# A change to a kernel

A Trainium2 kernel in Tile for eight cores. Each change is traced through the code before it is run; then its result is given, and at the end why.

## The inputs

From the reference program:

~~~python
kernel_name = 'mk_audio_tower_d1_tok_audfeat2048_r4_b63ad5'
~~~

The reference program's inputs, by name, type and shape, before any split over the cores:

~~~text
x: bfloat16 [128, 375, 64]
L0_tok_W: bfloat16 [1024, 512]
L0_tok_b: bfloat16 [512]
L0_tok_g1: bfloat16 [1024]
L0_tok_b1: bfloat16 [1024]
L0_tok_g2: bfloat16 [512]
L0_tok_b2: bfloat16 [512]
L0_attn_Wq: bfloat16 [512, 16, 128]
L0_attn_Wk: bfloat16 [512, 4, 128]
L0_attn_Wv: bfloat16 [512, 4, 128]
L0_attn_Wo: bfloat16 [2048, 512]
L0_ffn_gate_w: bfloat16 [512, 8]
L0_ffn_w1: bfloat16 [8, 512, 448]
L0_ffn_w2: bfloat16 [8, 448, 512]
L0_ffn_w3: bfloat16 [8, 512, 448]
L0_ffn_sw1: bfloat16 [512, 448]
L0_ffn_sw2: bfloat16 [448, 512]
L0_ffn_sw3: bfloat16 [512, 448]
L0_ffn_expert_bias: bfloat16 [8]
~~~

## The kernel

This version passes the check below.

~~~python
from concourse import mybir
import concourse.bass as bass
from concourse.masks import make_identity
from concourse.replica_groups import get_cc_xor_peer_info
F32 = mybir.dt.float32
F32R = mybir.dt.float32r
BF = mybir.dt.bfloat16
ACT = mybir.ActivationFunctionType
ALU = mybir.AluOpType
AX = mybir.AxisListType
NB = 16
NP = 23
NT = NB * NP
TS = [(0, 128), (128, 128), (256, 112)]
H, G, D = 16, 4, 128
E, HID = 8, 448
KB = 1024
EW = 3584 + 2048
def input_shard_spec():
    return {"x": (("core_a", "core_b", "hbm"), None, None)}
def kernel(tc, ins, outs):
    nc = tc.nc
    out = outs[0]
    x = ins["x"]
    with tc.sbuf_pool(name="wexp", bufs=1) as o1, tc.sbuf_pool(name="ovB", bufs=1) as ob, \
         tc.sbuf_pool(name="ovC", bufs=1) as oc, \
         tc.sbuf_pool(name="wts", bufs=1) as wp, tc.sbuf_pool(name="act", bufs=1) as ap, \
         tc.sbuf_pool(name="tmp", bufs=2) as tp:
        nc.scalar.preload_act_table_set("natural_log_exp_and_others")
        xt = [o1.tile([128, 1024], BF, name=f"xt{i}", offset=2 * KB * i) for i in range(3)]
        wtok = o1.tile([128, 8, 512], BF, name="wtok", offset=6 * KB)
        wr = o1.tile([128, 8, 512], F32R, name="wr", offset=14 * KB)
        xT = o1.tile([128, 8, NT], F32R, name="xT", offset=30 * KB)
        qs = [nc.sync, nc.scalar]
        n = 0
        for b in range(NB):
            t0 = b * NP
            while t0 < (b + 1) * NP:
                i = t0 // 128
                t1 = min((b + 1) * NP, (i + 1) * 128)
                p0 = t0 - b * NP
                src = x[b, p0 * 16:(p0 + t1 - t0) * 16, :].rearrange("(p i) f -> p (i f)", i=16)
                qs[n % 2].dma_start(out=xt[i][t0 - i * 128:t1 - i * 128, :], in_=src)
                n += 1
                t0 = t1
            if b == 5:
                vecs = wp.tile([16, 128], BF, name="vecs")
                nc.sync.dma_start(out=vecs[0:8, :], in_=ins["L0_tok_g1"].rearrange("(k p) -> k p", p=128))
                nc.scalar.dma_start(out=vecs[8:16, :], in_=ins["L0_tok_b1"].rearrange("(k p) -> k p", p=128))
        wsrc = ins["L0_tok_W"].rearrange("(k p) h -> p k h", p=128)
        for j in range(4):
            qs[j % 2].dma_start(out=wtok[:, 2 * j:2 * j + 2, :], in_=wsrc[:, 2 * j:2 * j + 2, :])
        bc = o1.tile([128, 3, 512], BF, name="bc", offset=42 * KB)
        for j, nm in enumerate(["L0_tok_b", "L0_tok_g2", "L0_tok_b2"]):
            nc.gpsimd.dma_start(out=bc[:, j, :], in_=ins[nm][:].partition_broadcast(128))
        ebias = wp.tile([128, 8], BF, name="ebias")
        nc.gpsimd.dma_start(out=ebias[:], in_=ins["L0_ffn_expert_bias"][:].partition_broadcast(128))
        wk = ob.tile([128, 4, 512], BF, name="wk", offset=0)
        nc.sync.dma_start(out=wk[:], in_=ins["L0_attn_Wk"].rearrange("(k p) h d -> p k (h d)", p=128))
        wv = ob.tile([128, 4, 512], BF, name="wv", offset=4 * KB)
        nc.sync.dma_start(out=wv[:], in_=ins["L0_attn_Wv"].rearrange("(k p) h d -> p k (h d)", p=128))
        wq = [oc.tile([128, 4, 512], BF, name=f"wq{g}", offset=4 * g * KB) for g in range(G)]
        qsrc = ins["L0_attn_Wq"].rearrange("(k p) h d -> p k (h d)", p=128)
        for g in range(G):
            nc.sync.dma_start(out=wq[g][:], in_=qsrc[:, :, g * 512:(g + 1) * 512])
        wo = [ob.tile([128, 4, 512], BF, name=f"wo{g}", offset=(8 + 4 * g) * KB) for g in range(G)]
        osrc = ins["L0_attn_Wo"].rearrange("(h p) c -> p h c", p=128)
        for g in range(G):
            nc.sync.dma_start(out=wo[g][:], in_=osrc[:, 4 * g:4 * g + 4, :])
        wg = wp.tile([128, 4, 8], BF, name="wg")
        nc.sync.dma_start(out=wg[:], in_=ins["L0_ffn_gate_w"].rearrange("(k p) e -> p k e", p=128))
        def load_ffn(t, s1, s3, s2):
            a = t[:, 0:3584].rearrange("p (k c) -> p k c", k=4)
            c = t[:, 3584:EW].rearrange("p (k c) -> p k c", k=4)
            s1 = s1.rearrange("(k p) h -> p k h", p=128)
            s3 = s3.rearrange("(k p) h -> p k h", p=128)
            nc.sync.dma_start(out=a[:, :, 0:384], in_=s1[:, :, 0:384])
            nc.sync.dma_start(out=a[:, :, 512:896], in_=s3[:, :, 0:384])
            nc.sync.dma_start(out=a[:, :, 384:448], in_=s3[:, :, 384:448])
            nc.sync.dma_start(out=a[:, :, 448:512], in_=s1[:, :, 384:448])
            nc.sync.dma_start(out=c[:, 0:3, :], in_=s2[0:384, :].rearrange("(k p) c -> p k c", p=128))
            nc.sync.dma_start(out=c[0:64, 3, :], in_=s2[384:448, :])
        wsh = wp.tile([128, EW], BF, name="wsh")
        load_ffn(wsh[:], ins["L0_ffn_sw1"], ins["L0_ffn_sw3"], ins["L0_ffn_sw2"])
        ident = wp.tile([128, 128], BF, name="ident")
        make_identity(nc, ident[:])
        identF = wp.tile([128, 128], F32, name="identF")
        nc.gpsimd.tensor_copy(identF[:], ident[:])
        ones = wp.tile([128, 128], BF, name="ones")
        nc.vector.memset(ones[:], 1.0)
        eps6 = wp.tile([128, 1], F32, name="eps6")
        nc.vector.memset(eps6[:], 1e-6)
        eps5 = wp.tile([128, 1], F32, name="eps5")
        nc.vector.memset(eps5[:], 1e-5)
        lnsc = wp.tile([128, 1], F32, name="lnsc")
        nc.vector.memset(lnsc[:], -0.5 * 4.852030263919617)
        iota8 = wp.tile([128, 3, 8], F32, name="iota8")
        nc.gpsimd.iota(iota8[:], pattern=[[0, 3], [1, 8]], base=0, channel_multiplier=0,
                       allow_small_or_imprecise_dtypes=True)
        wgr = wp.tile([128, 4, 8], F32R, name="wgr")
        def rstd_of(var, eps, P, nm):
            r = tp.tile([128, 1], F32, name="rs_" + nm, tag="rstd", bufs=6)
            nc.scalar.activation(r[:P], var, ACT.Ln, bias=eps[:P])
            nc.scalar.activation(r[:P], r[:P], ACT.Exp, scale=-0.5)
            return r
        def stats(src_chunks, P):
            nch = len(src_chunks)
            st = tp.tile([128, nch, 6], F32, name="st", tag=f"st{nch}", bufs=3)
            for j, s in enumerate(src_chunks):
                nc.vector.bn_stats(st[:P, j, :], s)
            mv = tp.tile([128, 2], F32, name="mv", tag="mv", bufs=6)
            nc.vector.bn_aggr(mv[:P], st[:P])
            return mv
        def neg_mean_rstd(mv, r, P):
            nb = tp.tile([128, 1], F32, name="nb", tag="nb", bufs=4)
            nc.vector.tensor_scalar(nb[:P], mv[:P, 0:1], r[:P], -1.0, ALU.mult, ALU.mult)
            return nb
        h1 = [ap.tile([128, 512], F32, name=f"h1_{i}") for i in range(3)]
        OC = 16 * KB
        xqT = oc.tile([128, 4, NT], BF, name="xqT", offset=OC)
        xqP = oc.tile([128, 4, NB, 32], BF, name="xqP", offset=OC + 3 * KB)
        kT = oc.tile([128, G, NT], BF, name="kT", offset=OC + 7 * KB)
        vt = oc.tile([128, 4, 512], BF, name="vt", offset=OC + 10 * KB)
        prob = [oc.tile([92, NB, 32], BF, name=f"prob{g}", offset=OC + (14 + g) * KB) for g in range(G)]
        oT = oc.tile([128, H, NT], BF, name="oT", offset=OC + 18 * KB)
        for g in range(G):
            nc.gpsimd.memset(prob[g][:], 0.0)
        nc.gpsimd.memset(xqP[:], 0.0)
        gb = wp.tile([128, 16], F32, name="gb")
        b1b = o1.tile([128, 8, 128], BF, name="b1b", offset=45 * KB)
        cb = o1.tile([128, 512], F32, name="cb", offset=47 * KB)
        cs = o1.tile([128, 512], F32, name="cs", offset=49 * KB)
        onesr = wp.tile([128, 128], F32R, name="onesr")
        nc.vector.tensor_copy(onesr[:], ones[:])
        with tc.psum_pool(name="ps1", bufs=2) as pp:
            pv_ = pp.tile([128, 16], BF, name="pvec", tag="tr")
            nc.tensor.transpose(pv_[:], vecs[:], ident[0:16, 0:16])
            nc.vector.tensor_copy(gb[:], pv_[:])
            nc.gpsimd.tensor_copy(b1b[:], gb[:, 8:16].unsqueeze(2).to_broadcast([128, 8, 128]))
            for i, (t0, P) in enumerate(TS):
                for q in range(2):
                    ptr = pp.tile([128, 4, 128], BF, name="ptr", tag="tr")
                    for k in range(4):
                        nc.tensor.transpose(ptr[:, k, :P], xt[i][:P, (4 * q + k) * 128:(4 * q + k + 1) * 128], ident[:P, :P])
                    if q:
                        nc.scalar.copy(xT[:, 4:8, t0:t0 + P], ptr[:, :, :P])
                    else:
                        nc.vector.tensor_copy(xT[:, 0:4, t0:t0 + P], ptr[:, :, :P])
            for k in range(8):
                if k % 2:
                    nc.scalar.activation(wr[:, k, :], wtok[:, k, :], ACT.Copy, scale=gb[:, k:k + 1])
                else:
                    nc.vector.tensor_scalar_mul(wr[:, k, :], wtok[:, k, :], gb[:, k:k + 1])
            mva, ra, na = [], [], []
            for i, (t0, P) in enumerate(TS):
                mv = stats([xt[i][:P, 0:512], xt[i][:P, 512:1024]], P)
                ra.append(rstd_of(mv[:P, 1:2], eps6, P, "a"))
                nm = tp.tile([128, 1], F32, name="nma", tag="nma", bufs=3)
                nc.vector.tensor_scalar_mul(nm[:P], mv[:P, 0:1], -1.0)
                na.append(nm)
            pw = []
            pb1 = pp.tile([128, 512], F32, name="pb1", tag="cst", bufs=2)
            for k in range(8):
                nc.tensor.matmul(pb1[:], b1b[:, k, :], wtok[:, k, :], start=(k == 0), stop=(k == 7))
            nc.vector.tensor_add(cb[:], pb1[:], bc[:, 0, :])
            for i, (t0, P) in enumerate(TS):
                ps = pp.tile([128, 512], F32, name="ps", tag="mm", bufs=3)
                for k in range(8):
                    nc.tensor.matmul(ps[:P], xT[:, k, t0:t0 + P], wr[:, k, :], start=(k == 0), stop=(k == 7))
                pw.append(ps)
                if i == 0:
                    pcs = pp.tile([128, 512], F32, name="pcs", tag="cst", bufs=2)
                    for k in range(8):
                        nc.tensor.matmul(pcs[:], onesr[:], wr[:, k, :], start=(k == 0), stop=(k == 7))
                    nc.scalar.copy(cs[:], pcs[:])
            hs, rs, ms = [], [], []
            for i, (t0, P) in enumerate(TS):
                hh = o1.tile([128, 512], F32, name=f"hh{i}", offset=(51 + 2 * i) * KB)
                nc.vector.scalar_tensor_tensor(hh[:P], cs[:P], na[i][:P], pw[i][:P], ALU.mult, ALU.add)
                nc.vector.scalar_tensor_tensor(hh[:P], hh[:P], ra[i][:P], cb[:P], ALU.mult, ALU.add)
                mv = stats([hh[:P]], P)
                rs.append(rstd_of(mv[:P, 1:2], eps6, P, "b"))
                ms.append(mv)
                hs.append(hh)
            xqs = []
            for i, (t0, P) in enumerate(TS):
                hh = hs[i]
                nc.vector.scalar_tensor_tensor(hh[:P], hh[:P], ms[i][:P, 0:1], bc[:P, 1, :], ALU.subtract, ALU.mult)
                nc.vector.scalar_tensor_tensor(h1[i][:P], hh[:P], rs[i][:P], bc[:P, 2, :], ALU.mult, ALU.add)
                mv = stats([h1[i][:P]], P)
                r = rstd_of(mv[:P, 1:2], eps5, P, "c")
                nb = neg_mean_rstd(mv, r, P)
                xq = o1.tile([128, 512], BF, name=f"xq{i}", offset=(57 + i) * KB)
                nc.scalar.activation(xq[:P], h1[i][:P], ACT.Identity, bias=nb[:P], scale=r[:P])
                xqs.append(xq)
                pt2 = pp.tile([128, 4, 128], BF, name="pt2", tag="tr")
                for k in range(4):
                    nc.tensor.transpose(pt2[:, k, :P], xq[:P, k * 128:(k + 1) * 128], ident[:P, :P])
                nc.scalar.copy(xqT[:, :, t0:t0 + P], pt2[:, :, :P])
        wx = o1.tile([128, E, EW], BF, name="wx", offset=0)
        for e in (6, 7, 0, 1, 2, 3, 4, 5):
            load_ffn(wx[:, e, :], ins["L0_ffn_w1"][e], ins["L0_ffn_w3"][e], ins["L0_ffn_w2"][e])
        with tc.psum_pool(name="ps2", bufs=1) as pp:
            def mm_bank():
                return pp.tile([128, 512], F32, name="mmb", tag="mm", bufs=5)
            nc.gpsimd.tensor_copy(xqP[:, :, :, 0:NP], xqT[:].rearrange("p k (b t) -> p k b t", t=NP))
            ks = []
            for g in range(G):
                pk = mm_bank()
                for k in range(4):
                    nc.tensor.matmul(pk[:, :NT], wk[:, k, g * 128:(g + 1) * 128], xqT[:, k, :NT],
                                     start=(k == 0), stop=(k == 3))
                kr = tp.tile([128, NT], BF, name="kr", tag="kr", bufs=2)
                nc.vector.tensor_copy(kr[:], pk[:, :NT])
                ksq = tp.tile([128, NT], BF, name="ksq", tag="ksq", bufs=2)
                nc.scalar.activation(ksq[:], pk[:, :NT], ACT.Square)
                ks.append((kr, ksq))
                pks = mm_bank()
                nc.tensor.matmul(pks[:, :NT], ones[:], ksq[:], start=True, stop=True)
                rk = tp.tile([128, NT], F32, name="rk", tag="rk", bufs=2)
                nc.scalar.activation(rk[:], pks[:, :NT], ACT.Ln, bias=eps6[:], scale=1.0 / 128)
                nc.scalar.activation(rk[:], rk[:], ACT.Exp, scale=-0.5)
                nc.vector.tensor_mul(kT[:, g, :], kr[:], rk[:])
            def emit_v(bb):
                pvv = mm_bank()
                for k in range(4):
                    nc.tensor.matmul(pvv[:], xqP[:, k, 4 * bb:4 * bb + 4, :], wv[:, k, :], start=(k == 0), stop=(k == 3))
                nc.scalar.copy(vt[:, bb, :], pvv[:])
            st_ = {}
            def emit_q(g):
                qT = tp.tile([128, NB, 4, NP], BF, name="qT", tag="qT")
                qsq = tp.tile([128, NB, 4, NP], BF, name="qsq", tag="qsq")
                for hh_ in range(4):
                    pq = mm_bank()
                    for k in range(4):
                        nc.tensor.matmul(pq[:, :NT], wq[g][:, k, hh_ * 128:(hh_ + 1) * 128], xqT[:, k, :NT],
                                         start=(k == 0), stop=(k == 3))
                    pqv = pq[:, :NT].rearrange("p (b t) -> p b t", t=NP)
                    if hh_ == 0:
                        nc.vector.tensor_copy(qT[:, :, hh_, :], pqv)
                    else:
                        nc.scalar.copy(qT[:, :, hh_, :], pqv)
                nc.vector.tensor_mul(qsq[:], qT[:], qT[:])
                st_["q", g] = (qT, qsq)
            def emit_s(g):
                qT, qsq = st_["q", g]
                pS = pp.tile([92, 512], F32, name="pS", tag="S", bufs=2)
                S = pS[:, 0:NT].rearrange("p (b t) -> p b t", t=NP)
                pr = pS[:, NT:NT + NB]
                for b in range(NB):
                    nc.tensor.matmul(S[:, b, :], qT[:, b], kT[:, g, b * NP:(b + 1) * NP],
                                     start=True, stop=True)
                for b in range(NB):
                    nc.tensor.matmul(pr[:, b:b + 1], qsq[:, b], ones[:, 0:1], start=True, stop=True)
                rq = tp.tile([92, NB], F32, name="rq", tag="rq")
                nc.scalar.activation(rq[:], pr, ACT.Ln, bias=eps6[:92], scale=1.0 / 128)
                nc.scalar.activation(rq[:], rq[:], ACT.Exp, bias=lnsc[:92], scale=-0.5)
                mx = tp.tile([92, NB], F32, name="mx", tag="mx")
                nc.vector.reduce_max(mx[:], S, axis=AX.X)
                sc = tp.tile([92, NB, NP], F32, name="sc", tag="sc")
                nc.vector.tensor_sub(sc[:], S, mx[:].unsqueeze(2).to_broadcast([92, NB, NP]))
                nc.vector.tensor_mul(sc[:], sc[:], rq[:].unsqueeze(2).to_broadcast([92, NB, NP]))
                nc.scalar.activation(sc[:], sc[:], ACT.Exp)
                st_["s", g] = sc
            def emit_p(g):
                sc = st_["s", g]
                sm = tp.tile([92, NB], F32, name="sm", tag="sm")
                nc.vector.reduce_sum(sm[:], sc[:], axis=AX.X)
                nc.vector.reciprocal(sm[:], sm[:])
                nc.vector.tensor_mul(prob[g][:, :, 0:NP], sc[:], sm[:].unsqueeze(2).to_broadcast([92, NB, NP]))
            def emit_t(g):
                pT = pp.tile([128, 4, 92], BF, name="pT", tag="pT")
                for bb in range(4):
                    nc.tensor.transpose(pT[:, bb, :], prob[g][:, 4 * bb:4 * bb + 4, :], ident[:92, :92])
                PT = tp.tile([128, 4, 92], BF, name="PT", tag="PT")
                nc.vector.tensor_copy(PT[:], pT[:])
                st_["t", g] = PT
            def emit_pv(g):
                PT = st_["t", g]
                for j in range(4):
                    po = mm_bank()
                    for bb in range(4):
                        nc.tensor.matmul(po[:, bb * 92:(bb + 1) * 92],
                                         vt[32 * j:32 * j + NP, bb, g * 128:(g + 1) * 128],
                                         PT[32 * j:32 * j + NP, bb, :], start=True, stop=True)
                    dst = oT[:, 4 * g:4 * g + 4, :].rearrange("p h (bb j t) -> p j bb h t", j=4, t=NP)[:, j]
                    src = po[:, :NT].rearrange("p (bb h t) -> p bb h t", h=4, t=NP)
                    if j % 2:
                        nc.scalar.copy(dst, src)
                    else:
                        nc.vector.tensor_copy(dst, src)
            emit_q(0)
            emit_v(0)
            emit_v(1)
            emit_s(0)
            emit_q(1)
            emit_v(2)
            emit_v(3)
            emit_s(1)
            emit_p(0)
            emit_q(2)
            emit_t(0)
            emit_s(2)
            emit_p(1)
            emit_pv(0)
            emit_q(3)
            emit_t(1)
            emit_s(3)
            emit_p(2)
            emit_pv(1)
            emit_t(2)
            emit_p(3)
            emit_pv(2)
            emit_t(3)
            emit_pv(3)
        h2 = h1
        xfT = oc.tile([128, 4, NT], BF, name="xfT", offset=0)
        xfR = oc.tile([128, 4, NT], F32R, name="xfR", offset=3 * KB)
        scT = oc.tile([8, NT], BF, name="scT", offset=9 * KB)
        nc.vector.tensor_copy(wgr[:], wg[:])
        sel = oc.tile([8, 8, 128], BF, name="sel", offset=10 * KB)
        nc.vector.tensor_copy(sel[:], ident[0:8, 0:8].unsqueeze(2).to_broadcast([8, 8, 128]))
        lg = ap.tile([128, 3, 8], F32, name="lg")
        nc.vector.memset(lg[:], 0.0)
        wsc = ap.tile([128, 3, 8], BF, name="wsc")
        with tc.psum_pool(name="ps3", bufs=2) as pp:
            pso = []
            def emit_wo(i):
                t0, P = TS[i]
                ps = pp.tile([128, 512], F32, name="pso", tag="mm")
                for h in range(H):
                    nc.tensor.matmul(ps[:P], oT[:, h, t0:t0 + P], wo[h // 4][:, h % 4, :], start=(h == 0), stop=(h == H - 1))
                nc.vector.tensor_add(h2[i][:P], ps[:P], h1[i][:P])
                mv = stats([h2[i][:P]], P)
                r = rstd_of(mv[:P, 1:2], eps5, P, "d")
                xf = tp.tile([128, 512], F32, name="xf", tag="hh", bufs=2)
                nc.vector.tensor_scalar(xf[:P], h2[i][:P], mv[:P, 0:1], r[:P], ALU.subtract, ALU.mult)
                return xf
            def emit_tr(i, xf):
                t0, P = TS[i]
                pt2 = pp.tile([128, 4, 128], F32, name="pt3", tag="tr")
                for k in range(4):
                    nc.tensor.transpose(pt2[:, k, :P], xf[:P, k * 128:(k + 1) * 128], identF[:P, :P])
                nc.vector.tensor_copy(xfT[:, :, t0:t0 + P], pt2[:, :, :P])
                nc.scalar.copy(xfR[:, :, t0:t0 + P], pt2[:, :, :P])
            def emit_gate(i):
                t0, P = TS[i]
                pl = pp.tile([128, 8], F32, name="pl", tag="pl")
                for k in range(4):
                    nc.tensor.matmul(pl[:P], xfR[:, k, t0:t0 + P], wgr[:, k, :], start=(k == 0), stop=(k == 3))
                nc.vector.tensor_copy(lg[:P, i, :], pl[:P])
            x0 = emit_wo(0)
            x1 = emit_wo(1)
            emit_tr(0, x0)
            x2 = emit_wo(2)
            emit_tr(1, x1)
            emit_gate(0)
            emit_gate(1)
            emit_tr(2, x2)
            emit_gate(2)
            def sm_tile(nm, w=8):
                return tp.tile([128, 3, w], F32, name=nm, tag=nm, bufs=1)
            def b8(t):
                return t[:].to_broadcast([128, 3, 8])
            nm = sm_tile("nm", 1)
            nc.vector.tensor_reduce(nm[:], lg[:], axis=AX.X, op=ALU.max)
            se = sm_tile("se")
            nc.vector.tensor_sub(se[:], lg[:], b8(nm))
            nc.scalar.activation(se[:], se[:], ACT.Exp)
            ssum = sm_tile("ssum", 1)
            nc.vector.reduce_sum(ssum[:], se[:], axis=AX.X)
            nc.vector.reciprocal(ssum[:], ssum[:])
            nc.vector.tensor_mul(se[:], se[:], b8(ssum))
            sb_ = sm_tile("sb_")
            nc.vector.tensor_add(sb_[:], se[:], ebias[:].unsqueeze(1).to_broadcast([128, 3, 8]))
            picks = []
            for rnd in range(2):
                m = sm_tile(f"m{rnd}", 1)
                nc.vector.tensor_reduce(m[:], sb_[:], axis=AX.X, op=ALU.max)
                eq = sm_tile(f"eq{rnd}")
                nc.vector.tensor_tensor(eq[:], sb_[:], b8(m), ALU.is_lt)
                nc.vector.scalar_tensor_tensor(eq[:], eq[:], 16.0, iota8[:], ALU.mult, ALU.add)
                ix = sm_tile(f"ix{rnd}", 1)
                nc.vector.tensor_reduce(ix[:], eq[:], axis=AX.X, op=ALU.min)
                oh = sm_tile(f"oh{rnd}")
                nc.vector.tensor_tensor(oh[:], iota8[:], b8(ix), ALU.is_equal)
                picks.append(oh)
                if rnd == 0:
                    nc.vector.scalar_tensor_tensor(sb_[:], oh[:], -1e30, sb_[:], ALU.mult, ALU.add)
            msk = sm_tile("msk")
            nc.vector.tensor_add(msk[:], picks[0][:], picks[1][:])
            nc.vector.tensor_mul(wsc[:], se[:], msk[:])
            pst = pp.tile([8, 3, 128], BF, name="pst", tag="pst", bufs=1)
            for i, (t0, P) in enumerate(TS):
                nc.tensor.transpose(pst[:, i, :P], wsc[:P, i, :], ident[:P, :P])
                nc.vector.tensor_copy(scT[:, t0:t0 + P], pst[:, i, :P])
        mine = oc.tile([128, 3, 512], BF, name="mine", offset=12 * KB)
        nc.gpsimd.memset(mine[96:128, 2, :], 0.0)
        every = ob.tile([128, 8, 3, 512], BF, name="every", offset=0)
        hT = oc.tile([128, 9, 4, NT], BF, name="hT", offset=OC)
        with tc.psum_pool(name="ps4", bufs=1) as pp:
            for e in range(-1, E):
                wt = wsh[:] if e < 0 else wx[:, e, :]
                a = wt[:, 0:3584].rearrange("p (k c) -> p k c", k=4)
                if e < 0:
                    src = xfT
                else:
                    src = tp.tile([128, 4, NT], BF, name="xs", tag="qT")
                    pb = pp.tile([128, 512], F32, name="pb", tag="mm", bufs=6)
                    nc.tensor.matmul(pb[:, :NT], sel[:, e, :], scT[:], start=True, stop=True)
                    nc.vector.tensor_tensor(src[:], xfT[:], pb[:, :NT].unsqueeze(1).to_broadcast([128, 4, NT]), ALU.mult)
                hv = hT[:, e + 1]
                for m in range(4):
                    if m < 3:
                        pa = pp.tile([128, 512], F32, name="pa", tag="mm", bufs=6)
                        pg = pp.tile([128, 512], F32, name="pg", tag="mm", bufs=6)
                        for w, pw in ((0, pa), (1, pg)):
                            for k in range(4):
                                nc.tensor.matmul(pw[:, :NT], a[:, k, w * 512 + m * 128:w * 512 + (m + 1) * 128], src[:, k, :],
                                                 start=(k == 0), stop=(k == 3))
                        sl = tp.tile([128, NT], BF, name="sl", tag="sl", bufs=3)
                        nc.scalar.activation(sl[:], pa[:, :NT], ACT.Silu)
                        nc.vector.tensor_mul(hv[:, m, :], sl[:], pg[:, :NT])
                    else:
                        pa = pp.tile([128, 512], F32, name="pa", tag="mm", bufs=6)
                        for k in range(4):
                            nc.tensor.matmul(pa[:, :NT], a[:, k, 384:512], src[:, k, :],
                                             start=(k == 0), stop=(k == 3))
                        sl = tp.tile([128, NT], BF, name="sl", tag="sl", bufs=3)
                        nc.scalar.activation(sl[0:64, :], pa[64:128, :NT], ACT.Silu)
                        nc.vector.tensor_mul(hv[0:64, m, :], sl[0:64, :], pa[0:64, :NT])
            for i, (t0, P) in enumerate(TS):
                py = pp.tile([128, 512], F32, name="py", tag="py", bufs=2)
                for e in range(-1, E):
                    wt = wsh[:] if e < 0 else wx[:, e, :]
                    c = wt[:, 3584:EW].rearrange("p (k c) -> p k c", k=4)
                    for k in range(4):
                        hi = 64 if k == 3 else 128
                        nc.tensor.matmul(py[:P], hT[0:hi, e + 1, k, t0:t0 + P], c[0:hi, k, :],
                                         start=(e < 0 and k == 0), stop=(e == E - 1 and k == 3))
                nc.vector.tensor_add(mine[:P, i, :], py[:P], h2[i][:P])
        of = out.rearrange("(r b) p c -> r (b p) c", r=8)
        with tc.collective(replica_groups=[list(range(8))], shared_outs=[every[:]], sems=3) as cc:
            for arm in tc.SwitchCoreId([mybir.EngineType.Pool]):
                rank = arm.logical % 8
                if rank != 0:
                    info = get_cc_xor_peer_info(arm.logical, rank, node_id_4=arm.node_id_4)
                    for i, (t0, P) in enumerate(TS):
                        cc.remote_dma(every[:, rank, i, :], mine[:, i, :], remote_sem=cc.sems[i],
                                      pid=info.peer_pid, routing_id=info.peer_routing_id,
                                      dma_engine_mask=info.peer_dma_mask)
                else:
                    cc.wait_entry_barrier(synchronizes=[every[:]])
                    need = sum(bin(get_cc_xor_peer_info(arm.logical + r, r, node_id_4=arm.node_id_4).peer_dma_mask).count("1")
                               for r in range(1, 8))
                    for i, (t0, P) in enumerate(TS):
                        nc.gpsimd.dma_start(out=of[0, t0:t0 + P, :], in_=mine[:P, i, :])
                        cc.wait_inc(cc.sems[i], need, acquire=[every[:, :, i, :]])
                        nc.gpsimd.dma_start(out=of[1:8, t0:t0 + P, :].rearrange("r p c -> p r c"), in_=every[:P, 1:8, i, :])
~~~

## The check

Each version is built for the chip and then run in the instruction-level simulator with its race detector on. The run must end, and the outputs must be finite and agree with the reference within bounds. A version can fail by a data race, a semaphore race, a deadlock, NaN or inf, wrong values, a read of memory that it has not written, or a refusal by the build. The simulator fills memory that was never written with NaN and refuses most reads of bytes that still belong to an earlier tile. Tile gives a tile its slot at its first write; tiles of one tag take their slots in the order in which the code first writes them, while other ready work may be reordered; a deadlock over slots is found when the kernel is built.

## Change 1, to the kernel above

~~~diff
--- before.py
+++ after.py
@@ -31,27 +31,31 @@
         wtok = o1.tile([128, 8, 512], BF, name="wtok", offset=6 * KB)
         wr = o1.tile([128, 8, 512], F32R, name="wr", offset=14 * KB)
         xT = o1.tile([128, 8, NT], F32R, name="xT", offset=30 * KB)
+        def load_x(q, i, row, b0, nb, p0, np_):
+            src = x[b0:b0 + nb, p0 * 16:(p0 + np_) * 16, :].rearrange("b (p i) f -> b p (i f)", i=16)
+            dst = xt[i][row:row + nb * np_, :]
+            if nb == 1:
+                q.dma_start(out=dst, in_=src[0])
+            else:
+                q.dma_start(out=dst.rearrange("(b p) f -> b p f", p=np_), in_=src)
+        vecs = wp.tile([16, 128], BF, name="vecs")
+        brow = wp.tile([1, 512], BF, name="brow")
+        load_x(nc.sync, 0, 0, 0, 5, 0, 23)
+        load_x(nc.scalar, 0, 115, 5, 1, 0, 13)
+        nc.scalar.dma_start(out=vecs[0:8, :], in_=ins["L0_tok_g1"].rearrange("(k p) -> k p", p=128))
+        load_x(nc.sync, 1, 10, 6, 5, 0, 23)
+        nc.scalar.dma_start(out=vecs[8:16, :], in_=ins["L0_tok_b1"].rearrange("(k p) -> k p", p=128))
+        load_x(nc.scalar, 1, 0, 5, 1, 13, 10)
+        load_x(nc.sync, 2, 20, 12, 4, 0, 23)
+        load_x(nc.scalar, 1, 125, 11, 1, 0, 3)
+        load_x(nc.scalar, 2, 0, 11, 1, 3, 20)
+        wsrc = ins["L0_tok_W"].rearrange("(k p) h -> p k h", p=128)
         qs = [nc.sync, nc.scalar]
-        n = 0
-        for b in range(NB):
-            t0 = b * NP
-            while t0 < (b + 1) * NP:
-                i = t0 // 128
-                t1 = min((b + 1) * NP, (i + 1) * 128)
-                p0 = t0 - b * NP
-                src = x[b, p0 * 16:(p0 + t1 - t0) * 16, :].rearrange("(p i) f -> p (i f)", i=16)
-                qs[n % 2].dma_start(out=xt[i][t0 - i * 128:t1 - i * 128, :], in_=src)
-                n += 1
-                t0 = t1
-            if b == 5:
-                vecs = wp.tile([16, 128], BF, name="vecs")
-                nc.sync.dma_start(out=vecs[0:8, :], in_=ins["L0_tok_g1"].rearrange("(k p) -> k p", p=128))
-                nc.scalar.dma_start(out=vecs[8:16, :], in_=ins["L0_tok_b1"].rearrange("(k p) -> k p", p=128))
-        wsrc = ins["L0_tok_W"].rearrange("(k p) h -> p k h", p=128)
         for j in range(4):
             qs[j % 2].dma_start(out=wtok[:, 2 * j:2 * j + 2, :], in_=wsrc[:, 2 * j:2 * j + 2, :])
-        bc = o1.tile([128, 3, 512], BF, name="bc", offset=42 * KB)
-        for j, nm in enumerate(["L0_tok_b", "L0_tok_g2", "L0_tok_b2"]):
+        nc.scalar.dma_start(out=brow[:], in_=ins["L0_tok_b"].rearrange("(o h) -> o h", o=1))
+        bc = o1.tile([128, 2, 512], BF, name="bc", offset=42 * KB)
+        for j, nm in enumerate(["L0_tok_g2", "L0_tok_b2"]):
             nc.gpsimd.dma_start(out=bc[:, j, :], in_=ins[nm][:].partition_broadcast(128))
         ebias = wp.tile([128, 8], BF, name="ebias")
         nc.gpsimd.dma_start(out=ebias[:], in_=ins["L0_ffn_expert_bias"][:].partition_broadcast(128))
@@ -127,95 +131,102 @@
             nc.gpsimd.memset(prob[g][:], 0.0)
         nc.gpsimd.memset(xqP[:], 0.0)
         gb = wp.tile([128, 16], F32, name="gb")
-        b1b = o1.tile([128, 8, 128], BF, name="b1b", offset=45 * KB)
-        cb = o1.tile([128, 512], F32, name="cb", offset=47 * KB)
-        cs = o1.tile([128, 512], F32, name="cs", offset=49 * KB)
-        onesr = wp.tile([128, 128], F32R, name="onesr")
-        nc.vector.tensor_copy(onesr[:], ones[:])
-        with tc.psum_pool(name="ps1", bufs=2) as pp:
-            pv_ = pp.tile([128, 16], BF, name="pvec", tag="tr")
+        gbr = wp.tile([128, 8, 2], F32R, name="gbr")
+        pick1 = wp.tile([1, 2], BF, name="pick1")
+        nc.vector.memset(pick1[:], 0.0)
+        nc.vector.memset(pick1[:, 1:2], 1.0)
+        cs = o1.tile([2, 512], F32R, name="cs", offset=47 * KB)
+        with tc.psum_pool(name="ps1", bufs=1) as pp:
+            pv_ = pp.tile([128, 16], BF, name="pvec", tag="sm", bufs=2)
             nc.tensor.transpose(pv_[:], vecs[:], ident[0:16, 0:16])
             nc.vector.tensor_copy(gb[:], pv_[:])
-            nc.gpsimd.tensor_copy(b1b[:], gb[:, 8:16].unsqueeze(2).to_broadcast([128, 8, 128]))
+            nc.vector.tensor_copy(gbr[:], pv_[:].rearrange("p (t k) -> p k t", t=2))
+            mx_, ep_ = [], []
             for i, (t0, P) in enumerate(TS):
                 for q in range(2):
-                    ptr = pp.tile([128, 4, 128], BF, name="ptr", tag="tr")
+                    ptr = pp.tile([128, 4, 128], BF, name="ptr", tag="tr", bufs=3)
                     for k in range(4):
                         nc.tensor.transpose(ptr[:, k, :P], xt[i][:P, (4 * q + k) * 128:(4 * q + k + 1) * 128], ident[:P, :P])
-                    if q:
-                        nc.scalar.copy(xT[:, 4:8, t0:t0 + P], ptr[:, :, :P])
-                    else:
-                        nc.vector.tensor_copy(xT[:, 0:4, t0:t0 + P], ptr[:, :, :P])
+                    for k in range(4):
+                        kk = 4 * q + k
+                        if k % 2:
+                            nc.scalar.activation(xT[:, kk, t0:t0 + P], ptr[:, k, :P], ACT.Copy, scale=gb[:, kk:kk + 1])
+                        else:
+                            nc.vector.tensor_scalar_mul(xT[:, kk, t0:t0 + P], ptr[:, k, :P], gb[:, kk:kk + 1])
+                mv = stats([xt[i][:P, 0:512], xt[i][:P, 512:1024]], P)
+                ms = tp.tile([128, 2], F32, name="ms", tag="ms", bufs=3)
+                nc.vector.tensor_scalar_mul(ms[:P, 0:1], mv[:P, 0:1], -1.0)
+                nc.scalar.activation(ms[:P, 1:2], mv[:P, 1:2], ACT.Ln, bias=eps6[:P])
+                nc.scalar.activation(ms[:P, 1:2], ms[:P, 1:2], ACT.Exp, scale=0.5)
+                epb = tp.tile([128, 1], F32, name="epb", tag="epb", bufs=3)
+                nc.vector.tensor_scalar(epb[:P], mv[:P, 1:2], 1e-6, 1e-6, ALU.add, ALU.mult)
+                ep_.append(epb)
+                pm = pp.tile([2, 128], F32, name="pm", tag="sm", bufs=2)
+                nc.tensor.transpose(pm[:, :P], ms[:P, :], identF[:P, :P])
+                al = tp.tile([2, 128], F32R, name="al", tag="al", bufs=3)
+                nc.vector.tensor_copy(al[:, :P], pm[:, :P])
+                mx_.append(al)
             for k in range(8):
                 if k % 2:
-                    nc.scalar.activation(wr[:, k, :], wtok[:, k, :], ACT.Copy, scale=gb[:, k:k + 1])
+                    nc.scalar.copy(wr[:, k, :], wtok[:, k, :])
                 else:
-                    nc.vector.tensor_scalar_mul(wr[:, k, :], wtok[:, k, :], gb[:, k:k + 1])
-            mva, ra, na = [], [], []
-            for i, (t0, P) in enumerate(TS):
-                mv = stats([xt[i][:P, 0:512], xt[i][:P, 512:1024]], P)
-                ra.append(rstd_of(mv[:P, 1:2], eps6, P, "a"))
-                nm = tp.tile([128, 1], F32, name="nma", tag="nma", bufs=3)
-                nc.vector.tensor_scalar_mul(nm[:P], mv[:P, 0:1], -1.0)
-                na.append(nm)
+                    nc.vector.tensor_copy(wr[:, k, :], wtok[:, k, :])
+            pcs = pp.tile([2, 512], F32, name="pcs", tag="sm", bufs=2)
             pw = []
-            pb1 = pp.tile([128, 512], F32, name="pb1", tag="cst", bufs=2)
-            for k in range(8):
-                nc.tensor.matmul(pb1[:], b1b[:, k, :], wtok[:, k, :], start=(k == 0), stop=(k == 7))
-            nc.vector.tensor_add(cb[:], pb1[:], bc[:, 0, :])
             for i, (t0, P) in enumerate(TS):
                 ps = pp.tile([128, 512], F32, name="ps", tag="mm", bufs=3)
                 for k in range(8):
-                    nc.tensor.matmul(ps[:P], xT[:, k, t0:t0 + P], wr[:, k, :], start=(k == 0), stop=(k == 7))
+                    if i == 0:
+                        nc.tensor.matmul(pcs[:], gbr[:, k, :], wr[:, k, :], start=(k == 0), stop=False)
+                    nc.tensor.matmul(ps[:P], xT[:, k, t0:t0 + P], wr[:, k, :], start=(k == 0), stop=False)
+                if i == 0:
+                    nc.tensor.matmul(pcs[:], pick1[:], brow[:], start=False, stop=True)
+                    nc.scalar.copy(cs[:], pcs[:])
                 pw.append(ps)
-                if i == 0:
-                    pcs = pp.tile([128, 512], F32, name="pcs", tag="cst", bufs=2)
-                    for k in range(8):
-                        nc.tensor.matmul(pcs[:], onesr[:], wr[:, k, :], start=(k == 0), stop=(k == 7))
-                    nc.scalar.copy(cs[:], pcs[:])
+            for i, (t0, P) in enumerate(TS):
+                nc.tensor.matmul(pw[i][:P], mx_[i][:, :P], cs[:], start=False, stop=True)
             hs, rs, ms = [], [], []
             for i, (t0, P) in enumerate(TS):
+                mv = stats([pw[i][:P]], P)
+                r = tp.tile([128, 1], F32, name="rs_b", tag="rstd", bufs=6)
+                nc.scalar.activation(r[:P], mv[:P, 1:2], ACT.Ln, bias=ep_[i][:P])
+                nc.scalar.activation(r[:P], r[:P], ACT.Exp, scale=-0.5)
                 hh = o1.tile([128, 512], F32, name=f"hh{i}", offset=(51 + 2 * i) * KB)
-                nc.vector.scalar_tensor_tensor(hh[:P], cs[:P], na[i][:P], pw[i][:P], ALU.mult, ALU.add)
-                nc.vector.scalar_tensor_tensor(hh[:P], hh[:P], ra[i][:P], cb[:P], ALU.mult, ALU.add)
-                mv = stats([hh[:P]], P)
-                rs.append(rstd_of(mv[:P, 1:2], eps6, P, "b"))
-                ms.append(mv)
-                hs.append(hh)
-            xqs = []
-            for i, (t0, P) in enumerate(TS):
-                hh = hs[i]
-                nc.vector.scalar_tensor_tensor(hh[:P], hh[:P], ms[i][:P, 0:1], bc[:P, 1, :], ALU.subtract, ALU.mult)
-                nc.vector.scalar_tensor_tensor(h1[i][:P], hh[:P], rs[i][:P], bc[:P, 2, :], ALU.mult, ALU.add)
+                nc.vector.scalar_tensor_tensor(hh[:P], pw[i][:P], mv[:P, 0:1], bc[:P, 0, :], ALU.subtract, ALU.mult)
+                nc.vector.scalar_tensor_tensor(h1[i][:P], hh[:P], r[:P], bc[:P, 1, :], ALU.mult, ALU.add)
                 mv = stats([h1[i][:P]], P)
                 r = rstd_of(mv[:P, 1:2], eps5, P, "c")
                 nb = neg_mean_rstd(mv, r, P)
                 xq = o1.tile([128, 512], BF, name=f"xq{i}", offset=(57 + i) * KB)
                 nc.scalar.activation(xq[:P], h1[i][:P], ACT.Identity, bias=nb[:P], scale=r[:P])
-                xqs.append(xq)
-                pt2 = pp.tile([128, 4, 128], BF, name="pt2", tag="tr")
+                pt2 = pp.tile([128, 4, 128], BF, name="pt2", tag="tr", bufs=3)
                 for k in range(4):
                     nc.tensor.transpose(pt2[:, k, :P], xq[:P, k * 128:(k + 1) * 128], ident[:P, :P])
                 nc.scalar.copy(xqT[:, :, t0:t0 + P], pt2[:, :, :P])
-        wx = o1.tile([128, E, EW], BF, name="wx", offset=0)
-        for e in (6, 7, 0, 1, 2, 3, 4, 5):
-            load_ffn(wx[:, e, :], ins["L0_ffn_w1"][e], ins["L0_ffn_w3"][e], ins["L0_ffn_w2"][e])
+        h2 = h1
+        xfT = oc.tile([128, 4, NT], BF, name="xfT", offset=0)
+        xfR = oc.tile([128, 4, NT], F32R, name="xfR", offset=3 * KB)
         with tc.psum_pool(name="ps2", bufs=1) as pp:
             def mm_bank():
-                return pp.tile([128, 512], F32, name="mmb", tag="mm", bufs=5)
-            nc.gpsimd.tensor_copy(xqP[:, :, :, 0:NP], xqT[:].rearrange("p k (b t) -> p k b t", t=NP))
+                return pp.tile([128, 512], F32, name="mmb", tag="mm", bufs=4)
+            nc.vector.tensor_copy(xqP[:, :, :, 0:NP], xqT[:].rearrange("p k (b t) -> p k b t", t=NP))
             ks = []
             for g in range(G):
                 pk = mm_bank()
                 for k in range(4):
                     nc.tensor.matmul(pk[:, :NT], wk[:, k, g * 128:(g + 1) * 128], xqT[:, k, :NT],
                                      start=(k == 0), stop=(k == 3))
-                kr = tp.tile([128, NT], BF, name="kr", tag="kr", bufs=2)
+                kr = o1.tile([128, NT], BF, name=f"kr{g}", offset=60 * KB + g * 736)
                 nc.vector.tensor_copy(kr[:], pk[:, :NT])
-                ksq = tp.tile([128, NT], BF, name="ksq", tag="ksq", bufs=2)
+                ksq = o1.tile([128, NT], BF, name=f"ksq{g}", offset=63 * KB + g * 736)
                 nc.scalar.activation(ksq[:], pk[:, :NT], ACT.Square)
                 ks.append((kr, ksq))
-                pks = mm_bank()
+            wx = o1.tile([128, E, EW], BF, name="wx", offset=0)
+            for e in (6, 7, 0, 1, 2, 3, 4, 5):
+                load_ffn(wx[:, e, :], ins["L0_ffn_w1"][e], ins["L0_ffn_w3"][e], ins["L0_ffn_w2"][e])
+            def emit_k2(g):
+                kr, ksq = ks[g]
+                pks = pp.tile([128, 512], F32, name="pks", tag="S", bufs=1)
                 nc.tensor.matmul(pks[:, :NT], ones[:], ksq[:], start=True, stop=True)
                 rk = tp.tile([128, NT], F32, name="rk", tag="rk", bufs=2)
                 nc.scalar.activation(rk[:], pks[:, :NT], ACT.Ln, bias=eps6[:], scale=1.0 / 128)
@@ -236,7 +247,7 @@
                         nc.tensor.matmul(pq[:, :NT], wq[g][:, k, hh_ * 128:(hh_ + 1) * 128], xqT[:, k, :NT],
                                          start=(k == 0), stop=(k == 3))
                     pqv = pq[:, :NT].rearrange("p (b t) -> p b t", t=NP)
-                    if hh_ == 0:
+                    if hh_ % 2 == 0:
                         nc.vector.tensor_copy(qT[:, :, hh_, :], pqv)
                     else:
                         nc.scalar.copy(qT[:, :, hh_, :], pqv)
@@ -244,7 +255,7 @@
                 st_["q", g] = (qT, qsq)
             def emit_s(g):
                 qT, qsq = st_["q", g]
-                pS = pp.tile([92, 512], F32, name="pS", tag="S", bufs=2)
+                pS = pp.tile([92, 512], F32, name="pS", tag="S", bufs=1)
                 S = pS[:, 0:NT].rearrange("p (b t) -> p b t", t=NP)
                 pr = pS[:, NT:NT + NB]
                 for b in range(NB):
@@ -269,7 +280,7 @@
                 nc.vector.reciprocal(sm[:], sm[:])
                 nc.vector.tensor_mul(prob[g][:, :, 0:NP], sc[:], sm[:].unsqueeze(2).to_broadcast([92, NB, NP]))
             def emit_t(g):
-                pT = pp.tile([128, 4, 92], BF, name="pT", tag="pT")
+                pT = pp.tile([128, 4, 92], BF, name="pT", tag="mm", bufs=4)
                 for bb in range(4):
                     nc.tensor.transpose(pT[:, bb, :], prob[g][:, 4 * bb:4 * bb + 4, :], ident[:92, :92])
                 PT = tp.tile([128, 4, 92], BF, name="PT", tag="PT")
@@ -289,33 +300,61 @@
                         nc.scalar.copy(dst, src)
                     else:
                         nc.vector.tensor_copy(dst, src)
+            pso = [pp.tile([128, 512], F32, name=f"pso{i}", tag=f"wo{i}", bufs=1) for i in range(3)]
+            def emit_wo(g, i):
+                t0, P = TS[i]
+                for h in range(4 * g, 4 * g + 4):
+                    nc.tensor.matmul(pso[i][:P], oT[:, h, t0:t0 + P], wo[g][:, h % 4, :], start=(h == 0), stop=(h == H - 1))
+            emit_k2(0)
             emit_q(0)
+            emit_k2(1)
             emit_v(0)
             emit_v(1)
+            emit_k2(2)
+            emit_v(2)
+            emit_v(3)
+            emit_k2(3)
             emit_s(0)
             emit_q(1)
-            emit_v(2)
-            emit_v(3)
+            emit_p(0)
             emit_s(1)
-            emit_p(0)
+            emit_t(0)
             emit_q(2)
-            emit_t(0)
+            emit_pv(0)
+            emit_p(1)
             emit_s(2)
-            emit_p(1)
-            emit_pv(0)
+            emit_t(1)
             emit_q(3)
-            emit_t(1)
+            emit_pv(1)
+            emit_p(2)
             emit_s(3)
-            emit_p(2)
-            emit_pv(1)
             emit_t(2)
+            for i in range(3):
+                emit_wo(0, i)
+            emit_pv(2)
             emit_p(3)
-            emit_pv(2)
+            for i in range(3):
+                emit_wo(1, i)
             emit_t(3)
+            for i in range(2):
+                emit_wo(2, i)
             emit_pv(3)
-        h2 = h1
-        xfT = oc.tile([128, 4, NT], BF, name="xfT", offset=0)
-        xfR = oc.tile([128, 4, NT], F32R, name="xfR", offset=3 * KB)
+            emit_wo(2, 2)
+            xfs = []
+            for i, (t0, P) in enumerate(TS):
+                emit_wo(3, i)
+            for i, (t0, P) in enumerate(TS):
+                nc.vector.tensor_add(h2[i][:P], pso[i][:P], h1[i][:P])
+                mv = stats([h2[i][:P]], P)
+                r = rstd_of(mv[:P, 1:2], eps5, P, "d")
+                xf = tp.tile([128, 512], F32, name="xf", tag="hh", bufs=2)
+                nc.vector.tensor_scalar(xf[:P], h2[i][:P], mv[:P, 0:1], r[:P], ALU.subtract, ALU.mult)
+                pt2 = mm_bank()
+                p4 = pt2[:].rearrange("p (k t) -> p k t", k=4)
+                for k in range(4):
+                    nc.tensor.transpose(p4[:, k, :P], xf[:P, k * 128:(k + 1) * 128], identF[:P, :P])
+                nc.vector.tensor_copy(xfT[:, :, t0:t0 + P], p4[:, :, :P])
+                nc.scalar.copy(xfR[:, :, t0:t0 + P], p4[:, :, :P])
         scT = oc.tile([8, NT], BF, name="scT", offset=9 * KB)
         nc.vector.tensor_copy(wgr[:], wg[:])
         sel = oc.tile([8, 8, 128], BF, name="sel", offset=10 * KB)
@@ -323,41 +362,41 @@
         lg = ap.tile([128, 3, 8], F32, name="lg")
         nc.vector.memset(lg[:], 0.0)
         wsc = ap.tile([128, 3, 8], BF, name="wsc")
-        with tc.psum_pool(name="ps3", bufs=2) as pp:
-            pso = []
-            def emit_wo(i):
-                t0, P = TS[i]
-                ps = pp.tile([128, 512], F32, name="pso", tag="mm")
-                for h in range(H):
-                    nc.tensor.matmul(ps[:P], oT[:, h, t0:t0 + P], wo[h // 4][:, h % 4, :], start=(h == 0), stop=(h == H - 1))
-                nc.vector.tensor_add(h2[i][:P], ps[:P], h1[i][:P])
-                mv = stats([h2[i][:P]], P)
-                r = rstd_of(mv[:P, 1:2], eps5, P, "d")
-                xf = tp.tile([128, 512], F32, name="xf", tag="hh", bufs=2)
-                nc.vector.tensor_scalar(xf[:P], h2[i][:P], mv[:P, 0:1], r[:P], ALU.subtract, ALU.mult)
-                return xf
-            def emit_tr(i, xf):
-                t0, P = TS[i]
-                pt2 = pp.tile([128, 4, 128], F32, name="pt3", tag="tr")
+        mine = oc.tile([128, 3, 512], BF, name="mine", offset=12 * KB)
+        nc.gpsimd.memset(mine[96:128, 2, :], 0.0)
+        every = ob.tile([128, 8, 3, 512], BF, name="every", offset=0)
+        hT = oc.tile([128, 9, 4, NT], BF, name="hT", offset=OC)
+        with tc.psum_pool(name="ps4", bufs=1) as pp:
+            def ffn_in(e, src, c0, c1):
+                n = c1 - c0
+                wt = wsh[:] if e < 0 else wx[:, e, :]
+                a = wt[:, 0:3584].rearrange("p (k c) -> p k c", k=4)
+                hv = hT[:, e + 1]
+                for m in range(4):
+                    pa = pp.tile([128, 512], F32, name="pa", tag="mm", bufs=5)
+                    sl = tp.tile([128, NT], BF, name="sl", tag="sl", bufs=3)
+                    if m < 3:
+                        pg = pp.tile([128, 512], F32, name="pg", tag="mm", bufs=5)
+                        for w, pw in ((0, pa), (1, pg)):
+                            for k in range(4):
+                                nc.tensor.matmul(pw[:, :n], a[:, k, w * 512 + m * 128:w * 512 + (m + 1) * 128], src[:, k, c0:c1],
+                                                 start=(k == 0), stop=(k == 3))
+                        nc.scalar.activation(sl[:, :n], pa[:, :n], ACT.Silu)
+                        nc.vector.tensor_mul(hv[:, m, c0:c1], sl[:, :n], pg[:, :n])
+                    else:
+                        for k in range(4):
+                            nc.tensor.matmul(pa[:, :n], a[:, k, 384:512], src[:, k, c0:c1],
+                                             start=(k == 0), stop=(k == 3))
+                        nc.scalar.activation(sl[0:64, :n], pa[64:128, :n], ACT.Silu)
+                        nc.vector.tensor_mul(hv[0:64, m, c0:c1], sl[0:64, :n], pa[0:64, :n])
+            pl = pp.tile([128, 3, 8], F32, name="pl", tag="pl")
+            for i, (t0, P) in enumerate(TS):
                 for k in range(4):
-                    nc.tensor.transpose(pt2[:, k, :P], xf[:P, k * 128:(k + 1) * 128], identF[:P, :P])
-                nc.vector.tensor_copy(xfT[:, :, t0:t0 + P], pt2[:, :, :P])
-                nc.scalar.copy(xfR[:, :, t0:t0 + P], pt2[:, :, :P])
-            def emit_gate(i):
-                t0, P = TS[i]
-                pl = pp.tile([128, 8], F32, name="pl", tag="pl")
-                for k in range(4):
-                    nc.tensor.matmul(pl[:P], xfR[:, k, t0:t0 + P], wgr[:, k, :], start=(k == 0), stop=(k == 3))
-                nc.vector.tensor_copy(lg[:P, i, :], pl[:P])
-            x0 = emit_wo(0)
-            x1 = emit_wo(1)
-            emit_tr(0, x0)
-            x2 = emit_wo(2)
-            emit_tr(1, x1)
-            emit_gate(0)
-            emit_gate(1)
-            emit_tr(2, x2)
-            emit_gate(2)
+                    nc.tensor.matmul(pl[:P, i, :], xfR[:, k, t0:t0 + P], wgr[:, k, :], start=(k == 0), stop=(k == 3))
+                nc.vector.tensor_copy(lg[:P, i, :], pl[:P, i, :])
+                if i == 1:
+                    ffn_in(-1, xfT, 0, 256)
+            ffn_in(-1, xfT, 256, NT)
             def sm_tile(nm, w=8):
                 return tp.tile([128, 3, w], F32, name=nm, tag=nm, bufs=1)
             def b8(t):
@@ -390,45 +429,16 @@
             msk = sm_tile("msk")
             nc.vector.tensor_add(msk[:], picks[0][:], picks[1][:])
             nc.vector.tensor_mul(wsc[:], se[:], msk[:])
-            pst = pp.tile([8, 3, 128], BF, name="pst", tag="pst", bufs=1)
+            pst = pp.tile([8, 3, 128], BF, name="pst", tag="pl")
             for i, (t0, P) in enumerate(TS):
                 nc.tensor.transpose(pst[:, i, :P], wsc[:P, i, :], ident[:P, :P])
                 nc.vector.tensor_copy(scT[:, t0:t0 + P], pst[:, i, :P])
-        mine = oc.tile([128, 3, 512], BF, name="mine", offset=12 * KB)
-        nc.gpsimd.memset(mine[96:128, 2, :], 0.0)
-        every = ob.tile([128, 8, 3, 512], BF, name="every", offset=0)
-        hT = oc.tile([128, 9, 4, NT], BF, name="hT", offset=OC)
-        with tc.psum_pool(name="ps4", bufs=1) as pp:
-            for e in range(-1, E):
-                wt = wsh[:] if e < 0 else wx[:, e, :]
-                a = wt[:, 0:3584].rearrange("p (k c) -> p k c", k=4)
-                if e < 0:
-                    src = xfT
-                else:
-                    src = tp.tile([128, 4, NT], BF, name="xs", tag="qT")
-                    pb = pp.tile([128, 512], F32, name="pb", tag="mm", bufs=6)
-                    nc.tensor.matmul(pb[:, :NT], sel[:, e, :], scT[:], start=True, stop=True)
-                    nc.vector.tensor_tensor(src[:], xfT[:], pb[:, :NT].unsqueeze(1).to_broadcast([128, 4, NT]), ALU.mult)
-                hv = hT[:, e + 1]
-                for m in range(4):
-                    if m < 3:
-                        pa = pp.tile([128, 512], F32, name="pa", tag="mm", bufs=6)
-                        pg = pp.tile([128, 512], F32, name="pg", tag="mm", bufs=6)
-                        for w, pw in ((0, pa), (1, pg)):
-                            for k in range(4):
-                                nc.tensor.matmul(pw[:, :NT], a[:, k, w * 512 + m * 128:w * 512 + (m + 1) * 128], src[:, k, :],
-                                                 start=(k == 0), stop=(k == 3))
-                        sl = tp.tile([128, NT], BF, name="sl", tag="sl", bufs=3)
-                        nc.scalar.activation(sl[:], pa[:, :NT], ACT.Silu)
-                        nc.vector.tensor_mul(hv[:, m, :], sl[:], pg[:, :NT])
-                    else:
-                        pa = pp.tile([128, 512], F32, name="pa", tag="mm", bufs=6)
-                        for k in range(4):
-                            nc.tensor.matmul(pa[:, :NT], a[:, k, 384:512], src[:, k, :],
-                                             start=(k == 0), stop=(k == 3))
-                        sl = tp.tile([128, NT], BF, name="sl", tag="sl", bufs=3)
-                        nc.scalar.activation(sl[0:64, :], pa[64:128, :NT], ACT.Silu)
-                        nc.vector.tensor_mul(hv[0:64, m, :], sl[0:64, :], pa[0:64, :NT])
+            for e in range(E):
+                src = tp.tile([128, 4, NT], BF, name="xs", tag="qT")
+                pb = pp.tile([128, 512], F32, name="pb", tag="mm", bufs=5)
+                nc.tensor.matmul(pb[:, :NT], sel[:, e, :], scT[:], start=True, stop=True)
+                nc.vector.tensor_tensor(src[:], xfT[:], pb[:, :NT].unsqueeze(1).to_broadcast([128, 4, NT]), ALU.mult)
+                ffn_in(e, src, 0, NT)
             for i, (t0, P) in enumerate(TS):
                 py = pp.tile([128, 512], F32, name="py", tag="py", bufs=2)
                 for e in range(-1, E):
~~~

### Trace

1. The hunks in order.
 - x load: 17 DMAs become 7 through `load_x`. `brow` [1,512] is added and `bc` shrinks to 2 rows.
 - ps1: `gb` now scales `xT` instead of `wr`. New are `gbr`, `pick1`, `cs` [2,512], `ms`, `epb`, `al`. Tags are sm 2, tr 3, mm 3.
 - LN: statistics are read straight from `pw`, with `ep_` as bias.
 - ps2: `kr{g}`/`ksq{g}` move into `o1` at 60 KB and 63 KB. `wx` loads sit between them and `emit_k2`. Tags are mm 4, S 1, wo0..2.
 - Wo is split per g, and `xfT`/`xfR` are filled inside ps2.
 - ps4: `ffn_in`, one `pl` bank for three groups, `pst` in tag pl, mm 5, py 2.

2. Row coverage of x.
 - Tile 0: 5·23 = 115 rows at 0..114, then b5 p0..12 at 115..127.
 - Tile 1: b5 p13..22 at 0..9, b6..10 at 10..124, b11 p0..2 at 125..127.
 - Tile 2: b11 p3..22 at 0..19, b12..15 (92 rows) at 20..111.
 - 128, 128 and 112 rows are all written.

3. Is `dst.rearrange("(b p) f -> b p f", p=np_)` a legal SBUF destination? Dim 1 steps one partition. The Trainium skill's DMA page warns that an SBUF side whose non-leading dim steps whole partitions mis-addresses, because the partition comes from dim 0 only. Here the pattern is [23 rows,5],[1 row,23],[1,1024], which folds exactly into [1 row,115],[1,1024], unlike the page's `(k p) f -> p k f`. Whether the builder folds it is not printed, so a real residue stays on this line.

4. ps1 algebra. `gbr` is `pv_` viewed as "p (t k) -> p k t", so column 0 is g1 and column 1 is b1. `pcs` row 0 is ΣgW and row 1 is ΣbW; `pick1` = [0,1] times `brow` adds tok_b to row 1. `al` is the transpose of `ms`, rows −mean and std (Exp of 0.5·Ln(var+1e-6)). So `pw` = xgW − mean·ΣgW + std·c = std·y. The second LN needs eps·std², and `epb` = (var+1e-6)·1e-6 supplies it. `bc[:,0]` is g2 and `bc[:,1]` is b2, matching the new indices. The values hold.

5. Accumulation in ps1. At i=0, `pcs` and `ps` groups interleave, but they sit in different banks (sm and mm), so neither start clears the other's bits. `pcs` closes with `stop=True` at `pick1`, before `nc.scalar.copy(cs...)`. `pw[i]` stays open until the `mx_`/`cs` matmul with start False; all three mm banks are held and no fourth is asked for. Banks: 2+3+3 = 8.

6. Operands. `al`, `cs`, `gbr` and `wr` are F32R, each written by a copy to that dtype; `pick1`/`brow` are both BF. F32 transpose of `ms[:P]` with `identF` gives F32 `pm`. `scalar_tensor_tensor(hh, pw, mv, bc)` has one PSUM tensor. Scaling PSUM `ptr` by `gb` uses Vector and Scalar only. No GpSimd PSUM access appears.

7. o1 bytes. `xT` is 8·368·4 = 11776 B from 30 KB, ending at 41.5 KB. `bc` is 42–44, `cs` 47–49, `hh` 51–57, `xq` 57–60 KB. `kr` runs 61440..64384 and `ksq` 64512..67456. None of these overlap. `wx` is 8·11264 = 90112 B at 0, and expert 5 covers 56320..67584, which contains every `kr` and `ksq`.

8. Question: do the `wx` loads, written in code before `emit_k2`, destroy `kr`/`ksq` before `emit_k2` reads them? `wx` is a distinct tile over the same bytes, and its slot comes at first write. A tile's release depends on all its accessors, so it includes `nc.tensor.matmul(pks..., ksq)` and `tensor_mul(kT..., kr, rk)`. The first `wx` DMA therefore waits for those. Does that close a cycle? `emit_k2` needs `ones`, `eps6`, a rk slot, bank S and `kT`'s bytes; none needs `wx`. The scheduler may run that other work ahead of the blocked DMAs, and no DMA needed by `emit_k2` follows them on sync. No cycle is found; only a delay.

9. ps2 slots. Banks: 4+1+3 = 8. Tag S in first-write order is pks0..3, pS0..3, and each is drained by its own rk or sc chain. `emit_s(0)` comes after `emit_k2(3)`, so `kT` is complete. Tag mm: pk0..3, then q(0), v, and later pT, po, pt2; every reader of each uses data produced earlier in code. `qT` with 2 slots: q(2) follows s(0). `sc` with 2 slots: p(0) and p(1) precede s(2). `PT`: t0, pv0, t1, pv1 and so on.

10. Wo. `pso[i]` have own tags, one bank each. `emit_wo(0)` follows `emit_pv(1)`, `emit_wo(2,*)` follows `emit_pv(2)`, `emit_wo(3)` follows `emit_pv(3)`. Start is at h=0 and stop at h=15 per bank, and no other group enters those banks. The sum is kept.

11. oc bytes. `xfT` (2944 B at 0) and `xfR` (3072..8960) overlap wq0..wq2. Their first writes follow `emit_q(3)` and wait for those releases. `scT` at 9 KB, `sel` 10–12 KB and `mine` 12–15 KB are disjoint from them. `hT` at 16 KB covers `oT` and `prob`, whose readers end in ps2.

12. ps4. Banks 5+1+2 = 8. `pl` holds three gate groups in sequence; group 1's start clears only bits, and group 0's data stays for its copy. A matmul of group 1 beside that copy would share a bank, and Tile's bank dependency orders them. `ffn_in(-1, xfT, 0, 256)` then 256..368 covers all 368 columns, and `hT` rows 0..63 at m=3 match the `hi` = 64 readers. `pst` takes the pl bank after the last `lg` copy. Experts write `hT` slots 1..8, and `py` reads all nine.

13. Weighing: algebra, banks and first writes all close. The riskiest access is `emit_k2` reading `ksq` under the `wx` range, closed by the release that waits on every accessor. The remaining doubt is the nested-partition DMA destination of step 3, which folds to consecutive rows. The forecast is a pass.

Verdict before the run: it passes the check (chance of passing: 68 in 100).

### Result

The version read memory that it had not written, or went out of bounds.

~~~text
concourse.bass_interp.WorkerFailure: Worker process crashed during simulation: 1 (exit code 1), 2 (exit code 1), 3 (exit code 1), 4 (exit code 1), 5 (exit code 1), 6 (exit code 1), 7 (exit code 1), 8 (exit code 1)
Worker 1 raised ValueError: xt0_113: access pattern [[23552, 5], [1, 23552]] at element offset 0, with 2-byte elements, spans bytes [0, 47104) of each partition, counted from the tensor's first byte there, but the tensor's bytes there are [0, 2048). On trn2 a run past the end does not wrap into the next partition: it lands on whatever is allocated after the tensor in the same one. Keep the access inside the tensor, or allocate one tensor that covers the whole range
(The other workers' errors are in this exception's `raised`, and on stderr.)
~~~

## Trying a fix

Step 3 raised this fault. The message's 5 is `nb`, its step 23552 is 23·1024 elements, and 47104 bytes are that run in a 2048-byte `xt0` row. A repair must keep `dst` as plain rows and group `(b p)` in DRAM, which keeps seven loads.

~~~diff
--- before.py
+++ after.py
@@ -33,10 +33,10 @@
         xT = o1.tile([128, 8, NT], F32R, name="xT", offset=30 * KB)
         def load_x(q, i, row, b0, nb, p0, np_):
-            src = x[b0:b0 + nb, p0 * 16:(p0 + np_) * 16, :].rearrange("b (p i) f -> b p (i f)", i=16)
+            src = x[b0:b0 + nb, p0 * 16:(p0 + np_) * 16, :]
             dst = xt[i][row:row + nb * np_, :]
             if nb == 1:
-                q.dma_start(out=dst, in_=src[0])
+                q.dma_start(out=dst, in_=src[0].rearrange("(p i) f -> p (i f)", i=16))
             else:
-                q.dma_start(out=dst.rearrange("(b p) f -> b p f", p=np_), in_=src)
+                q.dma_start(out=dst, in_=src.rearrange("b (p i) f -> (b p) (i f)", i=16))
         vecs = wp.tile([16, 128], BF, name="vecs")
         brow = wp.tile([1, 512], BF, name="brow")
~~~

Each merged destination is now 115 or 92 whole rows of `xt`, each 1024 elements wide, so no run leaves its 2048 bytes. The new risk is the DRAM grouping: it folds only if a batch of `x` holds exactly 368 rows. Values or a race behind the loads have not been tested, since the simulation stopped at this access. The build itself completed, which speaks against a slot deadlock. Chance of passing: 77 in 100.

The patched version was refused by the build.

~~~text
ValueError: Grouped output dimensions ["b", "p"] are not adjacent in the input
~~~

### A second try, on top of the first

The first try named the right fault, but its patch fell short: the build refuses the DRAM view before any simulation. The message names the group `["b", "p"]`, which occurs only in `src.rearrange("b (p i) f -> (b p) (i f)", i=16)`. One step over both needs the stride of `b` to be 23 patches of 16 rows, 368 rows. Likely a batch of `x` holds more rows than that, or the builder cannot join `b` to a part of a split dimension; the message does not say which. SBUF cannot take `b` and `p` as two dimensions, and DRAM refuses them as one. A repair has to give each batch its own DMA of at most 23 rows, inside `load_x`, so the queues, the order of the tiles and all later changes stay.

~~~diff
--- before.py
+++ after.py
@@ -34,9 +34,7 @@
         def load_x(q, i, row, b0, nb, p0, np_):
             src = x[b0:b0 + nb, p0 * 16:(p0 + np_) * 16, :]
-            dst = xt[i][row:row + nb * np_, :]
-            if nb == 1:
-                q.dma_start(out=dst, in_=src[0].rearrange("(p i) f -> p (i f)", i=16))
-            else:
-                q.dma_start(out=dst, in_=src.rearrange("b (p i) f -> (b p) (i f)", i=16))
+            for j in range(nb):
+                dst = xt[i][row + j * np_:row + (j + 1) * np_, :]
+                q.dma_start(out=dst, in_=src[j].rearrange("(p i) f -> p (i f)", i=16))
         vecs = wp.tile([16, 128], BF, name="vecs")
         brow = wp.tile([1, 512], BF, name="brow")
~~~

The view per batch is the one that the passing kernel used, and `src[j]` only picks a batch. The loads are 5, 5 and 4 whole batches plus four partial ones, 18 in all, and cover rows 0 to 127, 0 to 127 and 0 to 111 once each. No row run passes 2048 bytes. What remains is the rest of the change, never simulated past the loads: the open `pw` groups, the `wx` overlap and the values. Chance of passing: 80 in 100.

The patched version passed the check.

The runs confirm the cure, though not on a chip. It gives up merging the `x` loads; order and queues stay. `load_x` serves all calls, so none is left to mend. "must ... group `(b p)` in DRAM" is false: the passing patch does not. "occurs only" is false: `of` also groups `(b p)`. "has to give each batch its own DMA" is unproven.

## Why change 1 failed

The deciding rule is on the Trainium skill's DMA page: partitions come from dim 0 only, and later steps run inside that partition. The passing kernel was protected by a plain row slice for each piece of a batch. A chip would be harmed: the page reports, as measured on trn2, that such a DMA builds, runs and lands in unrelated SBUF bytes. This kernel was not run on a chip.

The trace in hindsight. Step 3 found the place and cited the right rule, then excused it: "folds exactly into [1 row,115],[1,1024]" assumed that the builder merges b with p, which nothing printed supports. In row-major order p and f are also contiguous, and that inner merge is the one that happened; it erases p's one-row step. The claim that the view is "unlike the page's `(k p) f -> p k f`" fails too: both leave a non-leading dim stepping whole partitions. Step 13 still listed the destination as a doubt, but restated the fold as fact and ranked the `wx` range as the riskier access. The patched version leaves that range as it was and passes. Step 2's row coverage is right but says nothing of the pattern's form. Two smaller statements are also wrong, without bearing on the result. Step 1's "17 DMAs" should be 18, since 16 batches are cut twice, at rows 128 and 256. Step 11's "covers `oT`" is only partly true: `hT` ends at byte 42880 of `oc`, inside `oT`'s 34816..46592. The trace named no second fault, and the passing run shows none.

To carry over. When a change merges several row-block DMAs into one by rearranging the SBUF side, write out the pattern and check that dim 0 alone steps partitions and that the later dims stay inside one row of the tensor. A split of the partition axis breaks this even where its blocks are consecutive rows.
